# A change to a kernel

A Trainium2 kernel in raw Bass. Each change is traced through the code before it is run; then its result is given, and at the end why.

## The inputs

From the reference program:

~~~python
kernel_name = 'mk_flamingo_gated_d1_seqx_r4_3d3011'
~~~

The reference program's inputs, by name, type and shape:

~~~text
x: float32 [4, 512, 512]
ctx_1024: float32 [4, 512, 256]
g_xattn: float32 [1]
g_ffn: float32 [1]
L0_xattn_in_proj_w: float32 [512, 256]
L0_xattn_conv_w: float32 [512, 4]
L0_xattn_conv_b: float32 [512]
L0_xattn_x_proj_w: float32 [48, 512]
L0_xattn_dt_proj_w: float32 [512, 16]
L0_xattn_dt_proj_b: float32 [512]
L0_xattn_A_log: float32 [512, 16]
L0_xattn_D: float32 [512]
L0_ffn_Wr: float32 [32, 512]
L0_ffn_U: float32 [32, 512, 16]
L0_ffn_V: float32 [32, 16, 512]
L0_ffn_attr: float32 [32, 32]
L0_ffn_Wa: float32 [1, 32]
~~~

## The kernel

This version passes the check below. Parts that the changes do not touch are left out, as marked.

~~~python
from contextlib import ExitStack
import concourse.bass as bass
from concourse import mybir
ALU = mybir.AluOpType
ACT = mybir.ActivationFunctionType
F32 = mybir.dt.float32
I32 = mybir.dt.int32
U32 = mybir.dt.uint32
P = 128
Q = 4
EPS = 1e-5
GATE_EPS = 1e-8
RING = 12
DECAYS = 3
BANKS = 3
U_RING = 6
POOL_SETS = [[2, 5], [2, 4, 6], [2, 4, 6], [1, 3, 5, 7]]
def flamingo(nc, x, ctx_t, g_xattn, g_ffn, in_w_t, conv_w, conv_b, x_w_t, dt_w_t, dt_b, a_log, d_skip,
             router_t, u_w, v_w, attr_t, attr_w, out):
    B, L, E = x.shape
    DM = ctx_t.shape[1]
    KD = DM // P
    DR = dt_w_t.shape[0]
    NS = a_log.shape[1]
    S = router_t.shape[1]
    R = u_w.shape[1] // S
    AD = attr_t.shape[0]
    TAPS = conv_w.shape[1]
    BROW = 32
    PAIRS = NS // 2
    TILES = B * Q
    BLOCKS = B * Q
    H = L // 2
    PHASE = [(b, k, 0, L) for b in range(B - 1) for k in range(Q)]
    PHASE += [(B - 1, k, c0, H) for c0 in (0, H) for k in range(Q)]
    F = len(PHASE)
    LAST = F - 1
    SPLIT = Q * (B - 1)
    EARLY = TILES - 2
    assert L == E == Q * P and S * R == Q * P and TAPS == 4 and NS == 16
    def rows_ready(T):
        return Q * (T // Q + 1) if T < EARLY else F
    def pool_pairs(b):
        return POOL_SETS[b]
    def pe_pairs(b):
        return [p for p in range(PAIRS) if p not in POOL_SETS[b]]
    def by_act(b, p):
        return b > 0 and p == pe_pairs(b)[-1]
    def on_pool(f, n):
        return n // 2 in POOL_SETS[PHASE[f][0]]
    def on_dve(f, n):
        return f == 0 and n < 2
    PE_TILES = [(f, n) for f in range(F) for n in range(NS) if not on_pool(f, n) and not on_dve(f, n)]
    POOL_TILES = [(f, p) for f in range(F) for p in pool_pairs(PHASE[f][0])]
    DIAGONALS = [(0, p) for p in pe_pairs(0)[1:] + [0]]
    DIAGONALS += [(b, p) for b in range(1, B) for p in pe_pairs(b) if not by_act(b, p)]
    by_pe = {tile: i for i, tile in enumerate(PE_TILES)}
    by_pool = {tile: i for i, tile in enumerate(POOL_TILES)}
    PE_LAST = dict(PE_TILES)
    def position(tile):
        return NS * tile[0] + tile[1]
    def first_phase(b):
        return PHASE.index((b, 0, 0, L if b + 1 < B else H))
    STATS = {}
    for T in range(EARLY):
        STATS.setdefault(rows_ready(T) + (0, 0, 1, 2)[T % Q] if rows_ready(T) < F else rows_ready(T), []).append(T)
    TURN = {}
    def pass_through(kind, i):
        TURN[kind, i] = len(TURN)
    pass_through("b", 0)
    pass_through("du", 0)
    for f in range(F):
        if f:
            pass_through("sz", f - 1)
        if f >= 6:
            pass_through("hug", f - 6)
        if PHASE[f][1] == Q - 1 and f < SPLIT:
            pass_through("b", f // Q + 1)
        if f < LAST:
            pass_through("du", f + 1)
        if Q <= f < EARLY + Q:
            pass_through("h", f - Q)
    for kind, i in [("sz", LAST), ("h", 14), ("h", 15), ("hug", 14), ("hug", 15)]:
        pass_through(kind, i)
    HELD = {11: [0, 1], 12: [2, 3], 13: [4, 5], 14: [6], 15: [7]}
    with ExitStack() as ctx:
        def sb(name, shape, dt=F32):
            return ctx.enter_context(nc.sbuf_tensor(name, shape, dt))
        def psum(name, shape):
            return ctx.enter_context(nc.psum_tensor(name, shape, F32))
        def sem(name):
            return ctx.enter_context(nc.semaphore(name))
# ... lines 93 to 123 left out
        c_bc = sb("c_bc", [P, NS, L])
        delta = sb("delta", [P, 2, L])
        du = sb("du", [P, L])
        du_t = sb("du_t", [P, 2, Q, P])
        da = sb("da", [P, DECAYS, L])
        state = sb("state", [P, RING, L])
        carry = sb("carry", [P, Q, NS])
# ... lines 131 to 157 left out
        bc_rows = nc.dram_tensor("bc_rows", [B * 2 * NS, L], F32).ap()
# ... lines 159 to 172 left out
        s_cst = sem("b_c_rows_stored")
        s_bbc = [sem(f"b_broadcast{i}") for i in range(PAIRS)]
        s_cbc = [sem(f"c_broadcast{i}") for i in range(PAIRS)]
        s_out = sem("out_stored")
        po_k = sem("pool_constants")
# ... lines 178 to 183 left out
        pe_turn = sem("pe_turned")
# ... lines 185 to 194 left out
        ac_turn = sem("act_turn_copied")
# ... lines 196 to 201 left out
        ac_e = sem("act_exp_scores")
        ac_out = sem("act_out")
        ve_tap = sem("dve_taps")
        ve_u = sem("dve_u")
        ve_dl = sem("dve_delta")
        ve_zs = sem("dve_z_statistics")
        ve_du = sem("dve_du")
        ve_dbu = sem("dve_dbu")
        ve_scan = sem("dve_scanned")
        ve_sz = sem("dve_silu_z")
        ve_x2 = sem("dve_gated_y_and_residual")
        ve_fs = sem("dve_residual_statistics")
        ve_top = sem("dve_top")
        ve_g = sem("dve_gates")
        ve_hug = sem("dve_gated_hu")
        po_diag = sem("pool_diagonals")
        po_dbu = sem("pool_dbu")
        po_du = sem("pool_du")
        po_carry = sem("pool_state_carried")
        po_cs = sem("pool_c_times_state")
        po_zs = sem("pool_z_scale")
        po_fs = sem("pool_f_scale")
        bank_open = [p_s[0], p_s[1], p_s[2], p_v, p_f]
        def conv_bank(q):
            return bank_open[q] if q < 5 else p_pr
        def conv_v(q):
            return x2[:, q // Q, q % Q, :] if q < 5 else vsp[:, :]
        def close_place(T, which):
            return c_bc[:, Q * which + T % Q, :]
        def h_of(T):
            return h[:, :] if T < EARLY else close_place(T, 0)
        def ht_of(T):
            return h_t[:, :, :] if T < EARLY else close_place(T, 1).rearrange("p (k m) -> p k m", m=P)
        def hug_of(T):
            return hug[:, :] if T < EARLY else close_place(T, 2)
        def hugt_of(T):
            return hug_t[:, :, :] if T < EARLY else close_place(T, 3).rearrange("p (k m) -> p k m", m=P)
        def ot_of(T):
            return ot[:, :] if T < EARLY else state[:, T % Q, :]
        p_y_rows = p_y[:, :, :].rearrange("p t m -> p (t m)")
        v_close = {14: p_v, 15: p_f}
# ... lines 243 to 245 left out
        def v_bank(T):
            return v_close.get(T, p_v)
        def hu_bank(T):
            return hu_close.get(T, p_f)
        def sc_bank(T):
            return sc_close.get(T, p_f)
        def turn_bank(kind, i):
            if kind in ("h", "hug") and i in turn_close:
                return turn_close[i][:, :].rearrange("p (t m) -> p t m", m=P)
            return p_tr
        def x2_of(T):
            return x2[:, T // Q % 2, T % Q, :]
        def slot(g):
            return state[:, g % RING, :]
        def diagonals_of(p):
            return pair_b[:, p, :].rearrange("p (n t m) -> p n t m", n=2, m=P)
        def rows_of_b(p):
            return pair_b[:, p, :].rearrange("p (n l) -> p n l", n=2)
        def broadcasts_of_b(b, p):
            return sum(p in pool_pairs(a) for a in range(b + 1)) + (p == 0)
        ZOPS = 6
        FOPS = 3
        GOPS = 9
        def wait_for_du(eng, f):
            if f:
                eng.wait_ge(po_du, f)
            else:
                eng.wait_ge(ve_du, 1)
        block = ctx.enter_context(nc.Block())
        @block.sync
        def _(eng):
            def load_ctx(b):
                eng.dma_start(cx[:, :, :], ctx_t[b].rearrange("(k p) l -> p k l", p=P)).then_inc(s_cx, 16)
            def load_x(b, k):
                eng.dma_start(xs[:, b % 2, k, :], x[b, k * P:(k + 1) * P, :]).then_inc(s_x[b % 2][k], 16)
            def store_bc(b):
                eng.wait_ge(ac_xd, b + 1)
                eng.dma_start(bc_rows[b * 2 * NS:(b + 1) * 2 * NS, :], xd[BROW:BROW + 2 * NS, :]).then_inc(s_cst, 16)
                eng.wait_ge(s_cst, 16 * (b + 1))
            def broadcast(b, row, dest):
                rows = bc_rows[b * 2 * NS + row:b * 2 * NS + row + 2, :].rearrange("a l -> (a l)")
                return eng.dma_start(dest.rearrange("p a l -> p (a l)"), rows.partition_broadcast(P))
            def broadcast_b(b, p):
                if b:
                    before = first_phase(b) - 1
                    if p in pool_pairs(b - 1):
                        eng.wait_ge(po_dbu, by_pool[before, p] + 1)
                    else:
                        eng.wait_ge(pe_dbu, by_pe[before, 2 * p + 1] + 1)
                broadcast(b, 2 * p, rows_of_b(p)).then_inc(s_bbc[p], 16)
            def broadcast_c(b, p):
                if b:
                    eng.wait_ge(po_cs, PAIRS * (Q * b - 1) + p + 1)
                broadcast(b, NS + 2 * p, c_bc[:, 2 * p:2 * p + 2, :]).then_inc(s_cbc[p], 16)
            def store_out(T):
                eng.wait_ge(ac_out, T + 1)
                eng.dma_start(out_rows[T * P:(T + 1) * P, :], ot_of(T)).then_inc(s_out, 16)
            by_rows = in_w_t.rearrange("(k p) e -> p k e", p=P)
            eng.dma_start(w_in[:, :, 0:P], by_rows[:, :, 0:P]).then_inc(s_first, 16)
            load_ctx(0)
            eng.dma_start(w_in[:, :, P:], by_rows[:, :, P:]).then_inc(s_rest, 16)
            eng.dma_start(cw[:, :, :], conv_w.rearrange("(c p) k -> p c k", p=P)).then_inc(s_conv, 16)
# ... lines 308 to 335 left out
            broadcast_b(0, 5)
            for p in range(3, PAIRS):
                broadcast_c(0, p)
            eng.dma_start(v_sb[:, :, :], v_w.rearrange("(c p) n -> p c n", p=P)).then_inc(s_uv, 16)
            for f in range(F):
# ... lines 341 to 345 left out
                if turning:
                    store_bc(b + 1)
                    broadcast_c(b + 1, 0)
                    broadcast_b(b + 1, pool_pairs(b + 1)[0])
                    broadcast_c(b + 1, 1)
                    broadcast_b(b + 1, pool_pairs(b + 1)[1])
# ... lines 352 to 369 left out
        def _(eng):
# ... lines 371 to 382 left out
            def diagonals(b, i):
                p = pe_pairs(b)[i]
                if by_act(b, p):
                    return
                if (b, p) == (0, 0):
                    eng.wait_ge(ve_dbu, 2)
                if i == 0 or b == 0:
                    eng.wait_ge(ac_turn, TURN["b", b] + 1)
                if b:
                    before = first_phase(b) - 1
                    if p in pool_pairs(b - 1):
                        eng.wait_ge(po_dbu, by_pool[before, p] + 1)
                    else:
                        eng.wait_ge(pe_dbu, by_pe[before, 2 * p + 1] + 1)
                rows = b_t[:, 2 * p:2 * p + 2, :].rearrange("p n t -> p (n t)")
                eng.affine_select(out=diagonals_of(p).rearrange("p n t m -> p (n t) m"),
                                  in_=rows.unsqueeze(2).to_broadcast([P, 2 * Q, P]),
                                  compare_op=ALU.is_equal, fill=0.0, base=0, pattern=[[0, 2 * Q], [-1, P]],
                                  channel_multiplier=1).then_inc(po_diag, 1)
            def times_u(f):
                b, k, c0, w = PHASE[f]
                eng.wait_ge(ve_dl, f + 1)
                eng.wait_ge(pe_turn, TURN["du", f - 1] + 1)
                eng.wait_ge(po_dbu, by_pool[f, pool_pairs(b)[0]])
                if f == 1:
                    eng.wait_ge(ve_dbu, 2)
                eng.tensor_tensor(du[:, 0:w], delta[:, f % 2, 0:w], u[:, (Q * b + k) % U_RING, c0:c0 + w],
                                  ALU.mult).then_inc(po_du, 1)
            def times_b(f, p):
                b, k, c0, w = PHASE[f]
                i = by_pool[f, p]
                if k == 0 and c0 == 0:
                    eng.wait_ge(s_bbc[p], 16 * broadcasts_of_b(b, p))
                if i >= 2:
                    before, q = POOL_TILES[i - 2]
                    eng.wait_ge(ve_scan, NS * before + 2 * q + 2)
                elif i == 1:
                    eng.wait_ge(ve_scan, 2)
                if p == pool_pairs(b)[0]:
                    wait_for_du(eng, f)
                eng.tensor_tensor(dbu[:, i % 2, :, 0:w], du[:, 0:w].unsqueeze(1).to_broadcast([P, 2, w]),
                                  rows_of_b(p)[:, :, c0:c0 + w], ALU.mult).then_inc(po_dbu, 1)
            def times_c(f, p):
                b, k, c0, w = PHASE[f]
                g = NS * f + 2 * p
                eng.wait_ge(ve_scan, g + 2)
                if k == 0:
                    eng.wait_ge(s_cbc[p], 16 * (b + 1))
                pair = state[:, g % RING:g % RING + 2, 0:w]
                if c0 + w < L:
                    eng.tensor_copy(carry[:, k, 2 * p:2 * p + 2], pair[:, :, w - 1]).then_inc(po_carry, 1)
                    eng.wait_ge(po_carry, PAIRS * (f - SPLIT) + p + 1)
                eng.tensor_tensor(pair, pair, c_bc[:, 2 * p:2 * p + 2, c0:c0 + w], ALU.mult).then_inc(po_cs, 1)
            def scale_of_z(b):
                eng.wait_ge(ve_zs, 2 * Q * (b + 1))
                if b >= 2:
                    eng.wait_ge(ac_z, 2 * Q * (b - 1))
                eng.tensor_tensor(zv[:, 0, :], zmv[:, :, 1], eps_c[:, :], ALU.add).then_inc(po_zs, 1)
                eng.wait_ge(po_zs, ZOPS * b + 1)
                eng.tensor_tensor(zv[:, 1, :], zv[:, 0, :], minus_half[:, :], ALU.pow).then_inc(po_zs, 1)
                eng.wait_ge(po_zs, ZOPS * b + 2)
                eng.tensor_tensor(zr[:, b % 2, 0, :], zv[:, 1, :], half[:, :], ALU.mult).then_inc(po_zs, 1)
                eng.tensor_tensor(zv[:, 0, :], zv[:, 1, :], minus_half[:, :], ALU.mult).then_inc(po_zs, 1)
                eng.wait_ge(po_zs, ZOPS * b + 4)
                eng.tensor_tensor(zr[:, b % 2, 1, :], zmv[:, :, 0], zv[:, 0, :], ALU.mult).then_inc(po_zs, 1)
                eng.wait_ge(po_zs, ZOPS * b + 5)
                eng.wait_ge(ac_k, 2)
                eng.tensor_scalar(zr[:, b % 2, 2:4, :], zr[:, b % 2, 0:2, :], gx[:, :], None, ALU.mult).then_inc(po_zs, 1)
            def scale_of_f(T):
                i = T % Q
                eng.wait_ge(ve_fs, FOPS * T + 3)
                if T >= Q:
                    eng.wait_ge(ac_h, T - Q + 1)
                eng.tensor_tensor(fr[:, i, 0:1], fmv[:, i, 1:2], minus_half[:, 0:1], ALU.pow).then_inc(po_fs, 1)
                eng.wait_ge(po_fs, 2 * T + 1)
                eng.tensor_scalar(fr[:, i, 1:2], fmv[:, i, 0:1], fr[:, i, 0:1], -1.0, ALU.mult, ALU.mult).then_inc(po_fs, 1)
            scale_of_z(0)
            diagonals(0, 1)
            diagonals(0, 2)
            times_b(0, pool_pairs(0)[0])
            for i in range(3, len(pe_pairs(0))):
                diagonals(0, i)
            for f in range(F):
                b, k, c0, w = PHASE[f]
                pairs = pool_pairs(b)
                turning = k == Q - 1 and b + 1 < B
                turned = k == 0 and b and c0 == 0
                many = len(pairs) == Q
                times_c(f, 0)
                if f == 0:
                    diagonals(0, 0)
                if many:
                    times_b(f, pairs[1])
                elif len(pairs) == 3:
                    times_b(f, pairs[1])
                if turned:
                    for i in range(3, len(pe_pairs(b)) - 1):
                        diagonals(b, i)
                for T in STATS.get(f - 1, [])[1:]:
                    scale_of_f(T)
                times_c(f, 1)
                if many:
                    times_b(f, pairs[2])
                if turned:
                    diagonals(b, len(pe_pairs(b)) - 1)
                times_c(f, 2)
                if not many:
                    times_b(f, pairs[-1])
                early_u = k == 0 and c0 == 0
                if early_u and not many:
                    times_u(f + 1)
                times_c(f, 3)
                if many:
                    times_b(f, pairs[3])
                if f < LAST and not (early_u and not many):
                    times_u(f + 1)
                times_c(f, 4)
                if f < LAST and PHASE[f + 1][0] == b and not many:
                    times_b(f + 1, pairs[0])
                if turning:
                    diagonals(b + 1, 0)
                if k == 0 and STATS.get(f):
                    scale_of_f(STATS[f][0])
                times_c(f, 5)
                if f < LAST and (PHASE[f + 1][0] != b or many):
                    times_b(f + 1, pool_pairs(PHASE[f + 1][0])[0])
                if k and STATS.get(f):
                    scale_of_f(STATS[f][0])
                if turning:
                    scale_of_z(b + 1)
                    diagonals(b + 1, 1)
                times_c(f, 6)
                if turning:
                    diagonals(b + 1, 2)
                times_c(f, 7)
            for T in range(EARLY, TILES):
                scale_of_f(T)
        @block.tensor
        def _(eng):
            def in_projection(q):
                b, e = q // Q, q % Q
                eng.wait_ge(s_cx, 16 * (b + 1))
                if q == 1:
                    eng.wait_ge(s_rest, 16)
                if q >= 5:
                    eng.wait_ge(ve_dl, q - 3)
                for k in range(KD):
                    mm = eng.matmul(conv_bank(q)[:, :], w_in[:, k, e * P:(e + 1) * P], cx[:, k, :],
                                    start=(k == 0), stop=(k == KD - 1))
                mm.then_inc(pe_in, 1)
            def small_projection(b, blocks):
                for k in blocks:
                    eng.wait_ge(ve_u, Q * b + Q if b else k + 1)
                    mm = eng.matmul(p_pr[0:BROW + 2 * NS, :], w_small[:, k, :], u[:, (Q * b + k) % U_RING, :],
                                    start=(k == 0), stop=(k == Q - 1))
                if Q - 1 in blocks:
                    mm.then_inc(pe_xd, 1)
            def dt_projection(f):
                b, e, c0, w = PHASE[f]
                eng.wait_ge(ac_xd, b + 1)
                if f:
                    eng.wait_ge(ve_dl, f)
                if f > 1:
                    eng.wait_ge(ve_u, min(f + Q, BLOCKS))
                eng.matmul(p_pr[:, 0:w], w_dt[:, e * P:(e + 1) * P], xd[0:DR + 1, c0:c0 + w],
                           start=True, stop=True).then_inc(pe_dt, 1)
            def bank_free(kind, i):
                if kind in ("h", "hug") and i in turn_close:
                    if kind == "hug":
                        eng.wait_ge(ac_turn, TURN["h", i] + 1)
                    else:
                        eng.wait_ge(ve_scan, NS * F)
                elif kind == "hug" and i == EARLY:
                    eng.wait_ge(ac_turn, TURN["h", i] + 1)
                elif TURN[kind, i]:
                    eng.wait_ge(ac_turn, TURN[kind, i])
            def turn_b(b):
                eng.wait_ge(ac_xd, b + 1)
                bank_free("b", b)
                for t in range(Q):
                    mm = eng.transpose(p_tr[:, t, 0:NS], xd[BROW:BROW + NS, t * P:(t + 1) * P],
                                       ident[BROW:BROW + NS, BROW:BROW + NS])
                mm.then_inc(pe_turn, 1)
            def turn(kind, i, source, blocks=Q):
                bank_free(kind, i)
                for k in range(blocks):
                    mm = eng.transpose(turn_bank(kind, i)[:, k, :], source[:, k * P:(k + 1) * P], ident[:, :])
                mm.then_inc(pe_turn, 1)
            def turn_du(f):
                wait_for_du(eng, f)
                turn("du", f, du[:, :], PHASE[f][3] // P)
            def turn_sz(f):
                eng.wait_ge(ve_sz, f + 1)
                turn("sz", f, zh[:, :], PHASE[f][3] // P)
            def turn_h(T):
                eng.wait_ge(ac_h, T + 1)
                turn("h", T, h_of(T))
            def turn_gated(T):
                eng.wait_ge(ve_hug, T + 1)
                turn("hug", T, hug_of(T))
            def make_dbu(f, n):
                b, k, c0, w = PHASE[f]
                g = NS * f + n
                if n == 0 or g == 2:
                    eng.wait_ge(ac_turn, TURN["du", f] + 1)
                if b == 0 and n == 0:
                    eng.wait_ge(po_diag, DIAGONALS.index((0, 0)) + 1)
                elif by_act(b, n // 2):
                    if k == 0 and c0 == 0:
                        eng.wait_ge(ac_diag, 2 * Q * (b - 1) + Q * (n % 2 + 1))
                elif k == 0 and c0 == 0 and n % 2 == 0:
                    eng.wait_ge(po_diag, DIAGONALS.index((b, n // 2)) + 1)
                if g >= BANKS:
                    eng.wait_ge(ve_scan, g - BANKS + 1)
                for t in range(w // P):
                    mm = eng.matmul(p_s[g % BANKS][:, t * P:(t + 1) * P], du_t[:, f % 2, t, :], diagonals_of(n // 2)[:, n % 2, c0 // P + t, :],
                                    start=(t == 0), stop=(t == w // P - 1))
                mm.then_inc(pe_dbu, 1)
            def skip(f):
                eng.wait_ge(ac_skip, f + 1)
                if f:
                    eng.wait_ge(ve_x2, 2 * f)
                else:
                    eng.wait_ge(ac_k, 4)
                for t in range(PHASE[f][3] // P):
                    mm = eng.matmul(p_y[:, t, :], skipped[:, t * P:(t + 1) * P], ident[:, :], is_transpose=True,
                                    start=(t == 0), stop=False)
                mm.then_inc(pe_skip, 1)
            def add_y(f, n):
                eng.wait_ge(po_cs, PAIRS * f + n // 2 + 1)
                blocks = PHASE[f][3] // P
                for t in range(blocks):
                    mm = eng.matmul(p_y[:, t, :], slot(NS * f + n)[:, t * P:(t + 1) * P], ident[:, :], is_transpose=True,
                                    start=False, stop=(n == NS - 1 and t == blocks - 1))
                mm.then_inc(pe_y, 1)
            def scores(T):
                eng.wait_ge(ac_turn, TURN["h", T] + 1)
                if T and T < EARLY:
                    eng.wait_ge(ve_hug, T)
                if T == EARLY:
                    eng.wait_ge(ve_scan, NS * F)
                if T > EARLY:
                    eng.wait_ge(ve_x2, 2 * F)
                for k in range(Q):
                    mm = eng.matmul(sc_bank(T)[:, 0:S], ht_of(T)[:, k, :], router[:, k, :], start=(k == 0), stop=(k == Q - 1))
                mm.then_inc(pe_sc, 1)
            def times_u_weights(T, blocks):
                if 0 in blocks:
                    if T < EARLY:
                        eng.wait_ge(ve_g, GOPS * (T + 1))
                    else:
                        eng.wait_ge(ve_hug, EARLY)
                for k in blocks:
                    mm = eng.matmul(hu_bank(T)[:, :], ht_of(T)[:, k, :], u_sb[:, k, :], start=(k == 0), stop=(k == Q - 1))
                if Q - 1 in blocks:
                    mm.then_inc(pe_hu, 1)
            def times_v(T, blocks):
                if 0 in blocks:
                    eng.wait_ge(ac_pre, T + 1)
                    eng.wait_ge(ac_turn, TURN["hug", T] + 1)
                for k in blocks:
                    mm = eng.matmul(v_bank(T)[:, :], hugt_of(T)[:, k, :], v_sb[:, k, :], start=False, stop=(k == Q - 1),
                                    skip_group_check=True)
                if Q - 1 in blocks:
                    mm.then_inc(pe_v, 1)
# ... lines 648 to 729 left out
        def _(eng):
            def conv_first(q):
                eng.wait_ge(pe_in, q + 1)
                if q >= 5:
                    eng.wait_ge(ve_dl, q - 3)
                eng.activation(conv_v(q), conv_bank(q)[:, :], ACT.Identity, bias=cb[:, q % Q:q % Q + 1],
                               scale=cw[:, q % Q, TAPS - 1:TAPS]).then_inc(ac_cv, 1)
            def tanh_v(q):
                eng.wait_ge(ve_tap, 3 * q + 3)
                eng.activation(conv_bank(q)[:, :], conv_v(q), ACT.Tanh).then_inc(ac_th, 1)
            def copy_small(b):
                eng.wait_ge(pe_xd, b + 1)
                if b:
                    eng.wait_ge(pe_dt, Q * b)
                    eng.wait_ge(s_cst, 16 * b)
                    eng.wait_ge(pe_turn, TURN["b", b - 1] + 1)
                eng.activation(xd[:, :], p_pr[0:BROW + 2 * NS, :], ACT.Identity, bias=one_row[:, :]).then_inc(ac_xd, 1)
# ... lines 747 to 762 left out
            def copy_turn(kind, i, dest):
                eng.wait_ge(pe_turn, TURN[kind, i] + 1)
                blocks = PHASE[i][3] // P if kind in ("du", "sz") else Q
                bank = turn_bank(kind, i)
                eng.activation(dest, bank[:, :, 0:NS] if kind == "b" else bank[:, 0:blocks, :], ACT.Copy).then_inc(ac_turn, 1)
            def copy_b(b):
                if b:
                    if b > 1:
                        eng.wait_ge(ac_diag, 2 * Q * (b - 1))
                    eng.wait_ge(po_diag, DIAGONALS.index((b, pe_pairs(b)[0])))
                copy_turn("b", b, b_t[:, :, :].rearrange("p n t -> p t n"))
            def copy_du(f):
                if f >= 2:
                    eng.wait_ge(pe_dbu, by_pe[f - 2, PE_LAST[f - 2]] + 1)
                copy_turn("du", f, du_t[:, f % 2, 0:PHASE[f][3] // P, :])
            def diagonals(b, part):
                p = pe_pairs(b)[-1]
                n = 2 * p + part // 2
                if part == 0:
                    before = first_phase(b) - 1
                    eng.wait_ge(ac_turn, TURN["b", b] + 1)
                    if p in pool_pairs(b - 1):
                        eng.wait_ge(po_dbu, by_pool[before, p] + 1)
                    else:
                        eng.wait_ge(pe_dbu, by_pe[before, 2 * p + 1] + 1)
                for t in range(part % 2 * 2, part % 2 * 2 + 2):
                    eng.activation(diagonals_of(p)[:, n % 2, t, :], ident[:, :], ACT.Copy,
                                   scale=b_t[:, n, t:t + 1]).then_inc(ac_diag, 1)
            def decay(f, n):
                b, k, c0, w = PHASE[f]
                g = NS * f + n
                if n == 0:
                    eng.wait_ge(ve_dl, f + 1)
                if (f, n) not in by_pe:
                    if g >= BANKS:
                        eng.wait_ge(ve_scan, g - BANKS + 1)
                    to = p_s[g % BANKS][:, 0:w]
                else:
                    i = by_pe[f, n]
                    if i >= DECAYS:
                        eng.wait_ge(ve_scan, position(PE_TILES[i - DECAYS]) + 1)
                    to = da[:, i % DECAYS, 0:w]
                eng.activation(to, delta[:, f % 2, 0:w], ACT.Exp, scale=a_neg[:, k, n:n + 1]).then_inc(ac_da, 1)
            def skip(f):
                b, k, c0, w = PHASE[f]
                if f:
                    eng.wait_ge(pe_skip, f)
                eng.activation(skipped[:, 0:w], u[:, (Q * b + k) % U_RING, c0:c0 + w], ACT.Copy,
                               scale=dsk[:, k:k + 1]).then_inc(ac_skip, 1)
# ... lines 812 to 826 left out
            def copy_sz(f):
                if f:
                    eng.wait_ge(ve_x2, 2 * f)
                copy_turn("sz", f, sz_t[:, 0:PHASE[f][3] // P, :])
            def normed(T):
                eng.wait_ge(po_fs, 2 * T + 2)
                if T and T < EARLY:
                    eng.wait_ge(pe_turn, TURN["h", T - 1] + 1)
                if T == EARLY:
                    eng.wait_ge(po_cs, PAIRS * F)
                eng.activation(h_of(T), x2_of(T), ACT.Identity, bias=fr[:, T % Q, 1:2],
                               scale=fr[:, T % Q, 0:1]).then_inc(ac_h, 1)
            def place_residual(T):
                if T < EARLY:
                    eng.wait_ge(ve_sz, T + 6)
                else:
                    eng.wait_ge(ve_x2, 2 * F)
                eng.activation(v_bank(T)[:, :], x2_of(T), ACT.Copy).then_inc(ac_pre, 1)
            def copy_h(T):
                if T and T < EARLY:
                    eng.wait_ge(pe_hu, T)
                copy_turn("h", T, ht_of(T))
            def exp_scores(T):
                eng.wait_ge(ve_top, 4 * T + 4)
                if T >= Q:
                    eng.wait_ge(ve_g, GOPS * (T - Q + 1))
                eng.activation(sc_bank(T)[:, S:2 * S], sc_bank(T)[:, 0:S], ACT.Exp, bias=nmx[:, T % Q:T % Q + 1],
                               accum_out=z_sum[:, T % Q:T % Q + 1]).then_inc(ac_e, 1)
            def copy_gated(T):
                if T and T < EARLY:
                    eng.wait_ge(pe_v, T)
                copy_turn("hug", T, hugt_of(T))
            def copy_out(T):
                eng.wait_ge(pe_v, T + 1)
                if T and T < EARLY:
                    eng.wait_ge(s_out, 16 * T)
                if T == EARLY:
                    eng.wait_ge(pe_y, NS * F)
                eng.activation(ot_of(T), v_bank(T)[:, :], ACT.Copy).then_inc(ac_out, 1)
# ... lines 866 to 955 left out
        def _(eng):
            def tap(q, s):
                if s == 1:
                    eng.wait_ge(ac_cv, q + 1)
                else:
                    eng.wait_ge(ve_tap, 3 * q + s - 1)
                eng.scalar_tensor_tensor(out=conv_v(q)[:, s:], in0=conv_bank(q)[:, 0:L - s],
                                         scalar=cw[:, q % Q, TAPS - 1 - s:TAPS - s], in1=conv_v(q)[:, s:],
                                         op0=ALU.mult, op1=ALU.add).then_inc(ve_tap, 1)
            def silu_u(q):
                eng.wait_ge(ac_th, q + 1)
                if q >= U_RING:
                    eng.wait_ge(ac_skip, q - U_RING + 1)
                eng.scalar_tensor_tensor(out=u[:, q % U_RING, :], in0=conv_bank(q)[:, :], scalar=1.0, in1=conv_v(q),
                                         op0=ALU.add, op1=ALU.mult).then_inc(ve_u, 1)
            def combine(f):
                w = PHASE[f][3]
                eng.wait_ge(ac_sp, 3 * f + 3)
                if f >= 2:
                    eng.wait_ge(ac_da, NS * (f - 1))
                    wait_for_du(eng, f - 2)
                eng.scalar_tensor_tensor(out=delta[:, f % 2, 0:w], in0=p_pr[:, 0:w], scalar=0.0, in1=vsp[:, 0:w],
                                         op0=ALU.max, op1=ALU.add).then_inc(ve_dl, 1)
            def z_statistics(q):
                b, k = q // Q, q % Q
                eng.wait_ge(s_x[b % 2][k], 16 * (b // 2 + 1))
                if q:
                    eng.wait_ge(ve_zs, 2 * q)
                eng.bn_stats(zst[:, :], xs[:, b % 2, k, :]).then_inc(ve_zs, 1)
                eng.wait_ge(ve_zs, 2 * q + 1)
                if b:
                    eng.wait_ge(po_zs, ZOPS * b)
                eng.bn_aggr(zmv[:, k, :], zst[:, :]).then_inc(ve_zs, 1)
            def scan(f, n):
# ... lines 990 to 998 left out
                else:
                    i = by_pe[f, n]
                    eng.wait_ge(pe_dbu, i + 1)
                    decayed, added = da[:, i % DECAYS, 0:w], p_s[g % BANKS][:, 0:w]
                eng.wait_ge(ac_da, g + 1)
                if g >= RING:
                    eng.wait_ge(pe_y, g - RING + 1)
                first = 0.0
                if c0:
                    eng.wait_ge(po_carry, PAIRS * (f - Q - SPLIT) + n // 2 + 1)
                    first = carry[:, k, n:n + 1]
                eng.tensor_tensor_scan(slot(g)[:, 0:w], decayed, added, first, ALU.mult, ALU.add).then_inc(ve_scan, 1)
            def first_dbu(n):
                if n == 0:
                    eng.wait_ge(s_bbc[0], 16)
                eng.tensor_tensor(dbu[:, 1, n, :], du[:, :], rows_of_b(0)[:, n, :], ALU.mult).then_inc(ve_dbu, 1)
            def silu_z(f):
                w = PHASE[f][3]
                eng.wait_ge(ac_z, 2 * f + 2)
                eng.scalar_tensor_tensor(out=zh[:, 0:w], in0=p_v[:, 0:w], scalar=1.0, in1=zh[:, 0:w], op0=ALU.add,
                                         op1=ALU.mult).then_inc(ve_sz, 1)
            def gate_y(f, part):
                b, k, c0, w = PHASE[f]
                cols, rows, blocks = slice(k * P, (k + 1) * P), slice(c0 // P, (c0 + w) // P), slice(0, w // P)
                if part == 0:
                    eng.wait_ge(pe_y, NS * (f + 1))
                    eng.wait_ge(ac_turn, TURN["sz", f] + 1)
                    eng.tensor_tensor(p_y[:, blocks, :], p_y[:, blocks, :], sz_t[:, blocks, :], ALU.mult).then_inc(ve_x2, 1)
                else:
                    eng.wait_ge(ve_x2, 2 * f + 1)
                    if b >= 2:
                        eng.wait_ge(ac_pre, Q * (b - 1))
                    if k == 0:
                        for j in range(Q):
                            eng.wait_ge(s_x[b % 2][j], 16 * (b // 2 + 1))
                    eng.tensor_tensor(x2[:, b % 2, rows, cols], p_y[:, blocks, :], xs[:, b % 2, rows, cols],
                                      ALU.add).then_inc(ve_x2, 1)
            def f_statistics(T, part):
                i = T % Q
                if part == 0:
                    eng.wait_ge(ve_x2, 2 * rows_ready(T))
                    eng.bn_stats(fst[:, i, :], x2_of(T)).then_inc(ve_fs, 1)
                elif part == 1:
                    eng.wait_ge(ve_fs, FOPS * T + 1)
                    if T >= Q:
                        eng.wait_ge(po_fs, 2 * (T - Q) + 2)
                    eng.bn_aggr(fmv[:, i, :], fst[:, i, :]).then_inc(ve_fs, 1)
                else:
                    eng.wait_ge(ve_fs, FOPS * T + 2)
                    eng.tensor_scalar(fmv[:, i, 1:2], fmv[:, i, 1:2], EPS, None, ALU.add).then_inc(ve_fs, 1)
            def best_two(T, part):
# ... lines 1050 to 1054 left out
                elif part == 1:
                    eng.wait_ge(ve_top, 4 * T + 1)
                    if T >= Q:
                        eng.wait_ge(ac_e, T - Q + 1)
                    eng.tensor_scalar(nmx[:, i:i + 1], top[:, i, 0:1], -1.0, None, ALU.mult).then_inc(ve_top, 1)
                    eng.max_index(top_i[:, i, :], top[:, i, :], sc).then_inc(ve_top, 1)
                else:
# ... lines 1062 to 1064 left out
            def gates(T, part):
# ... lines 1066 to 1069 left out
                if part == 0:
                    eng.wait_ge(ac_e, T + 1)
                    eng.wait_ge(ve_top, 4 * T + 4)
                    eng.scalar_tensor_tensor(out=e1, in0=iota_f[:, :], scalar=top_f[:, i, 0:1], in1=ex,
                                             op0=ALU.is_equal, op1=ALU.mult).then_inc(ve_g, 1)
                    eng.scalar_tensor_tensor(out=e2[:, i, :], in0=iota_f[:, :], scalar=top_f[:, i, 1:2], in1=ex,
                                             op0=ALU.is_equal, op1=ALU.mult).then_inc(ve_g, 1)
                elif part == 1:
                    made(2)
                    eng.scalar_tensor_tensor(out=em, in0=e1, scalar=1.0, in1=e2[:, i, :], op0=ALU.mult,
                                             op1=ALU.add, accum_out=a[:, 0:1]).then_inc(ve_g, 1)
                elif part == 2:
                    made(3)
                    eng.tensor_scalar(a[:, 1:2], z_sum[:, i:i + 1], GATE_EPS, a[:, 0:1], ALU.mult, ALU.add).then_inc(ve_g, 1)
                    eng.scalar_tensor_tensor(out=gsc[:, i, :], in0=em, scalar=1.0, in1=aw[:, :], op0=ALU.mult,
                                             op1=ALU.mult, accum_out=a[:, 3:4]).then_inc(ve_g, 1)
                    made(4)
                    eng.reciprocal(a[:, 2:3], a[:, 1:2]).then_inc(ve_g, 1)
                elif part == 3:
                    made(6)
                    eng.tensor_scalar(a[:, 4:5], a[:, 3:4], a[:, 2:3], 0.2, ALU.mult, ALU.mult).then_inc(ve_g, 1)
                elif part == 4:
                    made(7)
                    eng.tensor_scalar(a[:, 5:6], a[:, 4:5], 0.9, a[:, 2:3], ALU.add, ALU.mult).then_inc(ve_g, 1)
                else:
                    made(8)
                    eng.tensor_scalar(gw[:, i, :], em, a[:, 5:6], gf[:, :], ALU.mult, ALU.mult).then_inc(ve_g, 1)
            def gate_hu(T):
                eng.wait_ge(pe_hu, T + 1)
                eng.wait_ge(ve_g, GOPS * (T + 1))
                if T and T < EARLY:
                    eng.wait_ge(pe_turn, TURN["hug", T - 1] + 1)
                if T == 0:
                    eng.wait_ge(pe_k, 1)
                eng.tensor_tensor(hug_of(T).rearrange("p (s r) -> p s r", r=R),
                                  hu_bank(T)[:, :].rearrange("p (s r) -> p s r", r=R),
                                  gw[:, T % Q, :].unsqueeze(2).to_broadcast([P, S, R]), ALU.mult).then_inc(ve_hug, 1)
            eng.wait_ge(s_conv, 32)
            eng.tensor_scalar(cw[:, :, :], cw[:, :, :], 0.5, None, ALU.mult).then_inc(ve_k, 1)
            eng.tensor_scalar(cb[:, :], cb[:, :], 0.5, None, ALU.mult).then_inc(ve_k, 1)
            eng.wait_ge(ve_k, 2)
            def taps(q):
                for s in range(1, TAPS):
                    tap(q, s)
# ... lines 1114 to 1122 left out
            eng.wait_ge(ac_k, 1)
            eng.tensor_scalar(a_neg[:, :, :], a_neg[:, :, :], -1.0, None, ALU.mult).then_inc(ve_k, 1)
            for q in range(Q):
                z_statistics(q)
            combine(0)
            eng.wait_ge(ve_dl, 1)
            eng.tensor_tensor(du[:, :], delta[:, 0, :], u[:, 0, :], ALU.mult).then_inc(ve_du, 1)
            eng.wait_ge(ve_du, 1)
            first_dbu(0)
            first_dbu(1)
            for f in range(F):
                mid = f - 5 if f - 5 < EARLY else -1
                for n in range(NS):
# ... lines 1136 to 1158 left out
                    if n == 6 and mid >= 0:
                        gates(mid, 3)
                        gates(mid, 4)
                        gates(mid, 5)
                    if n == 7 and f < LAST:
                        combine(f + 1)
                    if n == 8 and f:
# ... lines 1166 to 1185 left out
                            gate_hu(mid)
                        for T in stats[1:]:
                            f_statistics(T, 0)
                    if n == 14:
                        for T in stats[1:]:
                            f_statistics(T, 1)
                        silu_z(f)
                        for T in stats[1:]:
                            f_statistics(T, 2)
                    if n == 15 and f + 5 < BLOCKS:
                        silu_u(f + 5)
            gate_y(LAST, 0)
            gate_y(LAST, 1)
            for part in range(3):
                f_statistics(14, part)
            f_statistics(15, 0)
            f_statistics(15, 1)
            f_statistics(15, 2)
            for T in range(EARLY, TILES):
# ... lines 1205 to 1210 left out
def kernel(**inputs):
# ... lines 1212 to 1238 left out
    for name, a in arrays.items():
        a = _np.ascontiguousarray(a)
        maps[f"in_{name}"] = a
        args.append(nc.dram_tensor(f"in_{name}", a.shape, _mybir.dt.from_np(a.dtype), kind="ExternalInput").ap())
    args.append(nc.dram_tensor("out_0", given["x"].shape, _mybir.dt.float32, kind="ExternalOutput").ap())
# ... lines 1244 to 1247 left out
~~~

## The check

Each version is built for the chip and then run in the instruction-level simulator with its race detector on. The run must end, and the outputs must be finite and agree with the reference within bounds. A version can fail by a data race, a semaphore race, a deadlock, NaN or inf, wrong values, a read of memory that it has not written, or a refusal by the build. The simulator fills memory that was never written with NaN and refuses most reads of bytes that still belong to an earlier tile. The race detector takes semaphore waits and drains, with what follows from them, as order. Queue order serves between TensorE's matmuls and transposes, except in the row-tile case below; on another engine it does not order a compute instruction's write after an earlier compute instruction's read, whatever the distance. It also counts as data races, when nothing orders them, two engines on one PSUM bank and 32-partition quadrant, reads included; two matmuls from different row tiles of one tiling mode into one bank and quadrant; and two Pool instructions in which different Q7 cores both read or both write the same 16 partitions, the cores being counted from each operand's start partition. A wait on an engine's compute instruction covers its earlier compute instructions. Most reads of SBUF or PSUM bytes last written under another tensor's name are refused, padding included.

## Change 1, to the kernel above

~~~diff
--- before.py
+++ after.py
@@ -14,7 +14,7 @@
 DECAYS = 3
 BANKS = 3
 U_RING = 6
-POOL_SETS = [[2, 5], [2, 4, 6], [2, 4, 6], [1, 3, 5, 7]]
+POOL_SETS = [[2, 5], [2, 4, 6], [2, 4, 6], [0, 2, 3, 5, 6]]
 def flamingo(nc, x, ctx_t, g_xattn, g_ffn, in_w_t, conv_w, conv_b, x_w_t, dt_w_t, dt_b, a_log, d_skip,
              router_t, u_w, v_w, attr_t, attr_w, out):
     B, L, E = x.shape
@@ -61,6 +61,10 @@
         return NS * tile[0] + tile[1]
     def first_phase(b):
         return PHASE.index((b, 0, 0, L if b + 1 < B else H))
+    C_BY_DVE = [(f, p) for f in range(SPLIT, F) for p in (1, 4)]
+    C_BY_POOL = [(f, p) for f in range(F) for p in range(PAIRS) if (f, p) not in C_BY_DVE]
+    c_by_dve = {pair: i for i, pair in enumerate(C_BY_DVE)}
+    c_by_pool = {pair: i for i, pair in enumerate(C_BY_POOL)}
     STATS = {}
     for T in range(EARLY):
         STATS.setdefault(rows_ready(T) + (0, 0, 1, 2)[T % Q] if rows_ready(T) < F else rows_ready(T), []).append(T)
@@ -208,6 +212,7 @@
         ve_du = sem("dve_du")
         ve_dbu = sem("dve_dbu")
         ve_scan = sem("dve_scanned")
+        ve_cs = sem("dve_c_times_state")
         ve_sz = sem("dve_silu_z")
         ve_x2 = sem("dve_gated_y_and_residual")
         ve_fs = sem("dve_residual_statistics")
@@ -218,6 +223,7 @@
         po_dbu = sem("pool_dbu")
         po_du = sem("pool_du")
         po_carry = sem("pool_state_carried")
+        ve_carry = sem("dve_state_carried")
         po_cs = sem("pool_c_times_state")
         po_zs = sem("pool_z_scale")
         po_fs = sem("pool_f_scale")
@@ -295,7 +301,7 @@
                 broadcast(b, 2 * p, rows_of_b(p)).then_inc(s_bbc[p], 16)
             def broadcast_c(b, p):
                 if b:
-                    eng.wait_ge(po_cs, PAIRS * (Q * b - 1) + p + 1)
+                    eng.wait_ge(po_cs, c_by_pool[first_phase(b) - 1, p] + 1)
                 broadcast(b, NS + 2 * p, c_bc[:, 2 * p:2 * p + 2, :]).then_inc(s_cbc[p], 16)
             def store_out(T):
                 eng.wait_ge(ac_out, T + 1)
@@ -424,6 +430,8 @@
                                   rows_of_b(p)[:, :, c0:c0 + w], ALU.mult).then_inc(po_dbu, 1)
             def times_c(f, p):
                 b, k, c0, w = PHASE[f]
+                if (f, p) in c_by_dve:
+                    return
                 g = NS * f + 2 * p
                 eng.wait_ge(ve_scan, g + 2)
                 if k == 0:
@@ -431,7 +439,7 @@
                 pair = state[:, g % RING:g % RING + 2, 0:w]
                 if c0 + w < L:
                     eng.tensor_copy(carry[:, k, 2 * p:2 * p + 2], pair[:, :, w - 1]).then_inc(po_carry, 1)
-                    eng.wait_ge(po_carry, PAIRS * (f - SPLIT) + p + 1)
+                    eng.wait_ge(po_carry, c_by_pool[f, p] - c_by_pool[SPLIT, 0] + 1)
                 eng.tensor_tensor(pair, pair, c_bc[:, 2 * p:2 * p + 2, c0:c0 + w], ALU.mult).then_inc(po_cs, 1)
             def scale_of_z(b):
                 eng.wait_ge(ve_zs, 2 * Q * (b + 1))
@@ -467,12 +475,13 @@
                 pairs = pool_pairs(b)
                 turning = k == Q - 1 and b + 1 < B
                 turned = k == 0 and b and c0 == 0
-                many = len(pairs) == Q
+                many = len(pairs) == 5
+                many_next = f < LAST and len(pool_pairs(PHASE[f + 1][0])) == 5
                 times_c(f, 0)
                 if f == 0:
                     diagonals(0, 0)
                 if many:
-                    times_b(f, pairs[1])
+                    times_b(f, pairs[2])
                 elif len(pairs) == 3:
                     times_b(f, pairs[1])
                 if turned:
@@ -481,19 +490,16 @@
                 for T in STATS.get(f - 1, [])[1:]:
                     scale_of_f(T)
                 times_c(f, 1)
-                if many:
-                    times_b(f, pairs[2])
                 if turned:
                     diagonals(b, len(pe_pairs(b)) - 1)
                 times_c(f, 2)
-                if not many:
-                    times_b(f, pairs[-1])
+                times_b(f, pairs[3] if many else pairs[-1])
                 early_u = k == 0 and c0 == 0
                 if early_u and not many:
                     times_u(f + 1)
                 times_c(f, 3)
                 if many:
-                    times_b(f, pairs[3])
+                    times_b(f, pairs[4])
                 if f < LAST and not (early_u and not many):
                     times_u(f + 1)
                 times_c(f, 4)
@@ -512,6 +518,8 @@
                     scale_of_z(b + 1)
                     diagonals(b + 1, 1)
                 times_c(f, 6)
+                if many_next:
+                    times_b(f + 1, pool_pairs(PHASE[f + 1][0])[1])
                 if turning:
                     diagonals(b + 1, 2)
                 times_c(f, 7)
@@ -609,7 +617,10 @@
                                     start=(t == 0), stop=False)
                 mm.then_inc(pe_skip, 1)
             def add_y(f, n):
-                eng.wait_ge(po_cs, PAIRS * f + n // 2 + 1)
+                if (f, n // 2) in c_by_dve:
+                    eng.wait_ge(ve_cs, c_by_dve[f, n // 2] + 1)
+                else:
+                    eng.wait_ge(po_cs, c_by_pool[f, n // 2] + 1)
                 blocks = PHASE[f][3] // P
                 for t in range(blocks):
                     mm = eng.matmul(p_y[:, t, :], slot(NS * f + n)[:, t * P:(t + 1) * P], ident[:, :], is_transpose=True,
@@ -833,7 +844,8 @@
                 if T and T < EARLY:
                     eng.wait_ge(pe_turn, TURN["h", T - 1] + 1)
                 if T == EARLY:
-                    eng.wait_ge(po_cs, PAIRS * F)
+                    eng.wait_ge(po_cs, len(C_BY_POOL))
+                    eng.wait_ge(ve_cs, len(C_BY_DVE))
                 eng.activation(h_of(T), x2_of(T), ACT.Identity, bias=fr[:, T % Q, 1:2],
                                scale=fr[:, T % Q, 0:1]).then_inc(ac_h, 1)
             def place_residual(T):
@@ -1005,13 +1017,27 @@
                     eng.wait_ge(pe_y, g - RING + 1)
                 first = 0.0
                 if c0:
-                    eng.wait_ge(po_carry, PAIRS * (f - Q - SPLIT) + n // 2 + 1)
+                    if (f - Q, n // 2) in c_by_dve:
+                        eng.wait_ge(ve_carry, c_by_dve[f - Q, n // 2] + 1)
+                    else:
+                        eng.wait_ge(po_carry, c_by_pool[f - Q, n // 2] - c_by_pool[SPLIT, 0] + 1)
                     first = carry[:, k, n:n + 1]
                 eng.tensor_tensor_scan(slot(g)[:, 0:w], decayed, added, first, ALU.mult, ALU.add).then_inc(ve_scan, 1)
             def first_dbu(n):
                 if n == 0:
                     eng.wait_ge(s_bbc[0], 16)
                 eng.tensor_tensor(dbu[:, 1, n, :], du[:, :], rows_of_b(0)[:, n, :], ALU.mult).then_inc(ve_dbu, 1)
+            def times_c(f, p):
+                b, k, c0, w = PHASE[f]
+                g = NS * f + 2 * p
+                eng.wait_ge(ve_scan, g + 2)
+                if k == 0:
+                    eng.wait_ge(s_cbc[p], 16 * (b + 1))
+                pair = state[:, g % RING:g % RING + 2, 0:w]
+                if c0 + w < L:
+                    eng.tensor_copy(carry[:, k, 2 * p:2 * p + 2], pair[:, :, w - 1]).then_inc(ve_carry, 1)
+                    eng.wait_ge(ve_carry, c_by_dve[f, p] + 1)
+                eng.tensor_tensor(pair, pair, c_bc[:, 2 * p:2 * p + 2, c0:c0 + w], ALU.mult).then_inc(ve_cs, 1)
             def silu_z(f):
                 w = PHASE[f][3]
                 eng.wait_ge(ac_z, 2 * f + 2)
@@ -1192,6 +1218,8 @@
                         silu_z(f)
                         for T in stats[1:]:
                             f_statistics(T, 2)
+                    if n % 2 == 0 and n and (f, n // 2 - 1) in c_by_dve:
+                        times_c(f, n // 2 - 1)
                     if n == 15 and f + 5 < BLOCKS:
                         silu_u(f + 5)
             gate_y(LAST, 0)
~~~

### Trace

1. The hunks, in order.
 - `POOL_SETS[3]` becomes [0, 2, 3, 5, 6], so `pe_pairs(3)` is [1, 4, 7] and `by_act` picks pair 7.
 - The tables `C_BY_DVE` and `C_BY_POOL` are added.
 - Semaphores `ve_cs` and `ve_carry` are added.
 - `broadcast_c` waits by table.
 - Pool `times_c` skips the VectorE pairs and counts `po_carry` by table.
 - The Pool schedule changes: five pairs, with `times_b(f + 1, pairs[1])` pulled ahead by `many_next`.
 - `add_y`, `normed` and `scan` wait on the matching semaphores.
 - VectorE gains `times_c`, called at n = 4 and n = 10.

2. Sizes. Tiles 14 and 15 are the last ones, so TILES = 16, B = 4, EARLY = 14, SPLIT = 12, F = 20. Phases 12 to 15 are (3, k, 0, 256) and 16 to 19 are (3, k, 256, 256). `C_BY_DVE` has 16 entries. `C_BY_POOL` has 96 + 8·6 = 144, and `c_by_pool[12, 0]` = 96. For f = 11 it gives 88 + p, so `broadcast_c(3, p)` waits 89 + p, equal to the old 8·11 + p + 1. No SBUF is added.

3. Does the Pool issue its dbu tiles in the order of `POOL_TILES`? In phase 11, `times_b(12, 0)` follows `times_c(11, 5)`, and `times_b(12, 2)` follows `times_c(11, 6)` through `many_next`. In phase 12, pair 3 follows `times_c(12, 0)`, pair 5 follows `times_c(12, 2)`, and pair 6 follows `times_c(12, 3)`. Pairs 0 and 2 of phase 13 come after `times_c` 5 and 6. The order is 0, 2, 3, 5, 6 every time. In phase 19 `f < LAST` stops both prefetches.

4. Can the two dbu slots lock up? Pair 3 needs scan n = 1, pair 5 needs n = 5, pair 6 needs n = 7, the next pair 0 needs n = 11 and the next pair 2 needs n = 13. Each is the scan that the preceding `times_c` already waited for. VectorE meets pair 3 at n = 6, pair 5 at n = 10 and pair 6 at n = 12, all issued earlier. There is no cycle.

5. Is `du` overwritten too soon? `times_u(f + 1)` waits `po_dbu` for `by_pool[f + 1, 0]`, the count of all tiles through phase f. The fifth, `times_b(f, pairs[4])`, is issued just before it. VectorE supplies `ve_dl` at n = 7, which needs no later Pool work.

6. Pair 0 returns to being a broadcast. `broadcasts_of_b(3, 0)` is 1 + 1, so the wait is 32, after the opening broadcast and the one for b = 3. `broadcast_b(3, 0)` waits for `by_pe[11, 1] + 1`, PE's last read of that diagonal. The printed lines show the first two broadcasts, pairs 0 and 2. The issue of pairs 3, 5 and 6 lies in lines 352 to 369, which are left out; a loop limited to four pairs would starve pair 6, but nothing printed shows that.

7. Diagonals. On Pool, `diagonals(3, 0)` is pair 1, `diagonals(3, 1)` is pair 4, and index 2 returns because `by_act` holds. `range(3, 2)` is empty. `DIAGONALS` lists (3, 1) and (3, 4) in that order. Pair 1 waits for PE at (11, 3) and pair 4 for Pool at (11, 4). ScalarE builds pair 7 after `by_pe[11, 15]`, the form that batches 1 and 2 already take with pair 7. `copy_b(3)` waits for the earlier diagonals by index of (3, 1).

8. `make_dbu` has the line `if n == 0 or g == 2:` for the wait on `TURN["du", f] + 1`. For f ≥ 12, pair 0 is no longer on PE, so the first PE tile is n = 2 with g = 16f + 2, and neither test holds. Is the read of `du_t[:, f % 2]` still ordered after ScalarE's `copy_du(f)`?
 In `TURN`, "h" f − 5 directly follows "du" f for f up to 18. `bank_free` for it waits `ac_turn` ≥ `TURN["h", f - 5]` = `TURN["du", f] + 1`, the very same value. For f = 19 the next user is "sz" 18, in phase 19, whose place against (19, 2) is left out.

9. A second path for f = 19. `make_dbu(19, 2)` waits `ve_scan` ≥ 304, which is scan (18, 15). That scan waited `ac_da` for decay (18, 15). A wait on an engine's compute instruction covers its earlier compute instructions, so the copy is ordered if ScalarE issues `copy_du(19)` before decay (18, 15). Pool makes du(19) after scan (18, 7), which leaves room for a mid-phase copy, but the ScalarE loop is in lines 866 to 955. This stays a real risk, not an established race.

10. VectorE `times_c`. At n = 4 it takes pair 1 (n = 2, 3), at n = 10 pair 4 (n = 8, 9). `wait_ge(ve_scan, g + 2)` covers both scans; the Trainium skill says the VectorE drain alone does not make a read-after-write safe, and this wait supplies the order. The copy of the last column into `carry` finishes before the in-place multiply through `ve_carry` ≥ `c_by_dve + 1`. Increments run (12,1), (12,4), (13,1), … as the table does. Operands are SBUF, all starting at partition 0. At f = 12 and 16, k == 0 brings the `s_cbc` wait.

11. Carry on Pool: pairs 0, 2, 3, 5, 6, 7 of f = 12 give 96 to 101, minus 96 plus 1 is 1 to 6; f = 15 ends at 24. Scan (16, n) waits for the matching `ve_carry` or `po_carry` value from f = 12, so `carry` is written before it is read.

12. PE and the ring. `add_y(f, 2)` waits for VectorE at n = 4 and `add_y(f, 8)` at n = 10. Scans n = 4 and 10 are Pool tiles, so they need no further `make_dbu`. Scan (f, 14) needs `pe_y` through (f, 2), and scan (f + 1, 4) through (f, 8); both products come earlier in VectorE's queue. The exact PE order is left out, but `skip(f)` also waits on `ve_x2` 2f, which holds `add_y(f, ·)` back behind `gate_y(f - 1)`.

13. PSUM and reuse. A Pool tile's decay goes to `p_s[g % BANKS]` after scan g − 3, the same condition as `make_dbu`, so the changed set leaves one owner per bank. At the close `normed(14)` waits `po_cs` 144 and `ve_cs` 16 before `h_of` overwrites rows of `c_bc`. `ot_of` waits for all of `pe_y`.

14. Weighing. Every count and order printed closes. The riskiest access is PE's read of `du_t` at n = 2 with its direct wait gone: `bank_free` for "h" carries it for phases 12 to 18, and the chain decay (18, 15), scan, `ve_scan` 304 probably carries phase 19. The next risk is the fifth broadcast in left-out lines. A pass is forecast, with a data race as the chief alternative.

Verdict before the run: it passes the check (chance of passing: 66 in 100).

### Result

The version failed with a data race.

~~~text
RaceCondition: Single-core race (core 0)
READ(du_t) without proper synchronization with prior op WRITE(du_t) which is Activation instruction #609, but this READ is only synchronized with Activation instructions through #608.
Prior Instruction I-5556 : ACT Activation wait:S[pe_turned]>=69 out=[dt.float32@du_t_set+512:[[1024, 128], [1, 256]]] in=[dt.float32@p_tr_set:[[512, 128], [1, 256]], 0, 1, 0] func=ActivationFunctionType.Copy  update:S[act_turn_copied]++1
Current Instruction I-3987 :  PE Matmult wait:S[dve_scanned]>=304 out=[dt.float32@p_s0_set:[[512, 128], [1, 128]]] in=[dt.float32@pair_b_set+1280:[[8192, 128], [1, 128]], dt.float32@du_t_set+512:[[1024, 128], [1, 128]]] start_tensor_calc=True stop_tensor_calc=False tile_size=(128, 128) tile_position=(0, 0) 
~~~

## Trying a fix

Steps 8 and 9 named it: PE's `make_dbu(19, 2)`, waiting only `dve_scanned` >= 304, covers ScalarE through #608; `copy_du(19)`, waiting `pe_turned` >= 69, is #609. The new `POOL_SETS[3]` moves the first PE tile past the test; that tile must wait in every phase.

~~~diff
--- before.py
+++ after.py
@@ -592,5 +592,5 @@
                 b, k, c0, w = PHASE[f]
                 g = NS * f + n
-                if n == 0 or g == 2:
+                if by_pe[f, n] == 0 or PE_TILES[by_pe[f, n] - 1][0] < f:
                     eng.wait_ge(ac_turn, TURN["du", f] + 1)
                 if b == 0 and n == 0:
~~~

The first PE tile of each phase now waits for its own copy; phase 19 waits `ac_turn` >= 69, and later tiles follow in PE's queue. Before the change, `make_dbu(19, 0)` waited for the same count, and tile n = 2 likely stands no earlier, so a new deadlock is unlikely. No semaphore or space is added. A second fault hidden in phase 19 or the close remains possible, but the printed counts agree, so a pass is expected. Chance of passing: 87 in 100.

The patched version passed the check.

The run confirms that the wait on the first PE tile cures the race; the patched version was not run on a chip. The fifth `POOL_SETS[3]` pair and VectorE's `times_c` stay. The cause's "must wait in every phase" is too wide: by step 8, `bank_free` covers phases 12 to 18 if the left-out PE lines place those "h" transposes ahead of the reads, and then the added wait is needed only in phase 19, the one phase that the message names. That "tile n = 2 likely stands no earlier" guesses at left-out lines.

## Why change 1 failed

Engines synchronize only through semaphores, as the Trainium skill's architecture overview states; the check takes semaphore waits and drains, with what follows from them, as order. Before the change pair 0 of batch 3 was on PE, so `n == 0` carried the wait in phases 12 to 19. A chip is exposed too: the matmul could read phase 17's values left in the slot.

The trace in hindsight. Step 8 found the lost wait and step 9 the exact place, phase 19 at n = 2, down to `ve_scan` ≥ 304. The error is in step 14: "Every count and order printed closes", with the scan chain that "probably carries phase 19". Step 9 had left that open, and closure was assumed from an unproved position of `copy_du(19)` before decay (18, 15).

The printed code did not show that position. `pass_through` gives no "h" turn directly after "du" 19, because `Q <= f < EARLY + Q` stops at f = 17, so the accidental cover that step 8 credits to phases 12 to 18 ends exactly there. `scan` order says nothing of a copy issued after the decay. With the explicit wait gone and no wait shown to take its place ahead of the read, a race should have been ranked first.

The fear in steps 6 and 14 of a missing fifth broadcast is not borne out: the patched version passed, and it alters only the guard.

To carry over. When a change moves tiles between engines, check each guard keyed to a fixed tile index, such as `n == 0`, against the new first tile of every phase. Another wait that happens to cover the copy must be shown to stand ahead of the read in every phase, the last included.
